# A change to a kernel

A Trainium2 kernel in Tile for eight cores. Each change is traced through the code before it is run; then its result is given, and at the end why.

## The reference

~~~python
import numpy as np
import jax
import jax.numpy as jnp
def _softmax(x, axis=-1):
    return jax.nn.softmax(x, axis=axis)
def _gelu(x):
    return jax.nn.gelu(x, approximate=True)
def _silu(x):
    return jax.nn.silu(x)
def _sigmoid(x):
    return jax.nn.sigmoid(x)
def _layernorm(x, axis=-1, eps=1e-05):
    m = jnp.mean(x, axis=axis, keepdims=True)
    v = jnp.var(x, axis=axis, keepdims=True)
    return (x - m) / jnp.sqrt(v + eps)
def _scatter_add(tgt, idx, src, axis=0):
    return tgt.at[idx].add(src)
def _segment_sum(src, seg, n):
    return jax.ops.segment_sum(src, seg, n)
kernel_name = 'mk_adaln_d1_jaxref_r4_b4c9d0'
def setup_float32(seed: int=0):
    np.random.seed(seed)
    _w = jnp.asarray
    def _L0_attn_setup():
        import jax, jax.numpy as jnp
        import numpy as np
        B, S, D = (2, 512, 256)
        H = 16
        HD = D // H
        WINDOW = 128
        key = jax.random.key(0)
        ks = jax.random.split(key, 9)
        sd = 1.0 / np.sqrt(D)
        return {'x': jax.random.normal(ks[0], (B, S, D), dtype=jnp.float32), 'Wq': jax.random.normal(ks[1], (D, D), dtype=jnp.float32) * sd, 'bq': jnp.zeros((D,), dtype=jnp.float32), 'Wk': jax.random.normal(ks[2], (D, D), dtype=jnp.float32) * sd, 'bk': jnp.zeros((D,), dtype=jnp.float32), 'Wv': jax.random.normal(ks[3], (D, D), dtype=jnp.float32) * sd, 'bv': jnp.zeros((D,), dtype=jnp.float32), 'Wo': jax.random.normal(ks[4], (D, D), dtype=jnp.float32) * sd, 'bo': jnp.zeros((D,), dtype=jnp.float32)}
    _L0_attn_in = _L0_attn_setup()
    def _L0_ffn_setup():
        import jax, jax.numpy as jnp
        import numpy as np
        D_MODEL = 256
        D_FF = 1024
        NUM_EXPERTS = 8
        TOP_K = 2
        SEQ = 256
        BATCH = 2
        key = jax.random.key(0)
        ks = jax.random.split(key, 7)
        s = 0.02
        x = jax.random.normal(ks[0], (SEQ, BATCH, D_MODEL), dtype=jnp.float32)
        gate_w = jax.random.normal(ks[1], (D_MODEL, NUM_EXPERTS), dtype=jnp.float32) * s
        gate_b = jnp.zeros((NUM_EXPERTS,), dtype=jnp.float32)
        W1 = jax.random.normal(ks[2], (NUM_EXPERTS, D_MODEL, D_FF), dtype=jnp.float32) * s
        b1 = jnp.zeros((NUM_EXPERTS, D_FF), dtype=jnp.float32)
        W2 = jax.random.normal(ks[3], (NUM_EXPERTS, D_FF, D_MODEL), dtype=jnp.float32) * s
        b2 = jnp.zeros((NUM_EXPERTS, D_MODEL), dtype=jnp.float32)
        return {'x': x, 'gate_w': gate_w, 'gate_b': gate_b, 'W1': W1, 'b1': b1, 'W2': W2, 'b2': b2}
    _L0_ffn_in = _L0_ffn_setup()
    _L0_c = _w((lambda *s: np.random.randn(*s).astype(np.float32) * 0.05)(1, 256))
    _L0_wmod = _w((lambda *s: np.random.randn(*s).astype(np.float32) * 0.05)(256, 6 * 256) * 256 ** (-0.5))
    _d = {'L0_attn_x': _L0_attn_in['x'], 'L0_attn_Wq': _L0_attn_in['Wq'], 'L0_attn_bq': _L0_attn_in['bq'], 'L0_attn_Wk': _L0_attn_in['Wk'], 'L0_attn_bk': _L0_attn_in['bk'], 'L0_attn_Wv': _L0_attn_in['Wv'], 'L0_attn_bv': _L0_attn_in['bv'], 'L0_attn_Wo': _L0_attn_in['Wo'], 'L0_attn_bo': _L0_attn_in['bo'], 'L0_ffn_gate_w': _L0_ffn_in['gate_w'], 'L0_ffn_gate_b': _L0_ffn_in['gate_b'], 'L0_ffn_W1': _L0_ffn_in['W1'], 'L0_ffn_b1': _L0_ffn_in['b1'], 'L0_ffn_W2': _L0_ffn_in['W2'], 'L0_ffn_b2': _L0_ffn_in['b2'], 'L0_c': _L0_c, 'L0_wmod': _L0_wmod}
    _x0 = _d['L0_attn_x']
    _d['L0_attn_x'] = jax.random.normal(jax.random.fold_in(jax.random.key(0), 1), (1, 4096, 256), dtype=_x0.dtype)
    del _x0
    return _d
def reference_float32(L0_attn_x, L0_attn_Wq, L0_attn_bq, L0_attn_Wk, L0_attn_bk, L0_attn_Wv, L0_attn_bv, L0_attn_Wo, L0_attn_bo, L0_ffn_gate_w, L0_ffn_gate_b, L0_ffn_W1, L0_ffn_b1, L0_ffn_W2, L0_ffn_b2, L0_c, L0_wmod):
    def _L0_attn_ref(x, Wq, bq, Wk, bk, Wv, bv, Wo, bo):
        import jax, jax.numpy as jnp
        import numpy as np
        B, S, D = (2, 512, 256)
        H = 16
        HD = D // H
        WINDOW = 128
        b, s, d = x.shape
        q = (x @ Wq + bq).reshape(b, s, H, HD).transpose(0, 2, 1, 3)
        k = (x @ Wk + bk).reshape(b, s, H, HD).transpose(0, 2, 1, 3)
        v = (x @ Wv + bv).reshape(b, s, H, HD).transpose(0, 2, 1, 3)
        rows = jnp.arange(s)[:, None]
        cols = jnp.arange(s)[None, :]
        mask = cols <= rows + WINDOW
        scores = jnp.einsum('bhqd,bhkd->bhqk', q, k) / jnp.sqrt(jnp.float32(HD))
        scores = jnp.where(mask[None, None], scores, -jnp.inf)
        attn = jax.nn.softmax(scores, axis=-1)
        out = jnp.einsum('bhqk,bhkd->bhqd', attn, v)
        out = out.transpose(0, 2, 1, 3).reshape(b, s, d)
        return out @ Wo + bo
    def _L0_ffn_ref(x, gate_w, gate_b, W1, b1, W2, b2):
        import jax, jax.numpy as jnp
        import numpy as np
        D_MODEL = 256
        D_FF = 1024
        NUM_EXPERTS = 8
        TOP_K = 2
        SEQ = 256
        BATCH = 2
        S, B, D = x.shape
        x_flat = x.reshape(-1, D)
        scores = x_flat @ gate_w + gate_b
        topk_vals, topk_idx = jax.lax.top_k(scores, TOP_K)
        topk_probs = jax.nn.softmax(topk_vals, axis=-1)
        one_hot = jax.nn.one_hot(topk_idx, NUM_EXPERTS, dtype=x.dtype)
        combine = jnp.einsum('tk,tke->te', topk_probs, one_hot)
        h = jax.nn.relu(jnp.einsum('td,edf->etf', x_flat, W1) + b1[:, None, :])
        y = jnp.einsum('etf,efd->etd', h, W2) + b2[:, None, :]
        out = jnp.einsum('te,etd->td', combine, y)
        return out.reshape(S, B, D)
    x = L0_attn_x
    mod = (_silu(L0_c) @ L0_wmod).reshape(L0_c.shape[0], 6, 1, -1)
    sa, ca, ga, sb, cb, gb = (mod[:, 0], mod[:, 1], mod[:, 2], mod[:, 3], mod[:, 4], mod[:, 5])
    ga = (2 * (ga >= 0) - 1) * jnp.maximum(jnp.abs(ga), 0.25)
    gb = (2 * (gb >= 0) - 1) * jnp.maximum(jnp.abs(gb), 0.25)
    h = _layernorm(x, axis=-1) * (1 + ca) + sa
    x = x + ga * _L0_attn_ref(h, L0_attn_Wq, L0_attn_bq, L0_attn_Wk, L0_attn_bk, L0_attn_Wv, L0_attn_bv, L0_attn_Wo, L0_attn_bo)
    h = _layernorm(x, axis=-1) * (1 + cb) + sb
    x = x + gb * _L0_ffn_ref(h, L0_ffn_gate_w, L0_ffn_gate_b, L0_ffn_W1, L0_ffn_b1, L0_ffn_W2, L0_ffn_b2)
    return x
_drawn_inputs = setup_float32
def setup_float32(seed=0):
    import zlib
    import numpy as np
    out = dict(_drawn_inputs(seed))
    spreads = {'L0_attn_bq': (0.0, 0.8),
     'L0_attn_bk': (0.0, 0.8),
     'L0_attn_bv': (0.0, 0.309),
     'L0_attn_bo': (0.0, 0.324),
     'L0_ffn_gate_b': (0.0, 0.419),
     'L0_ffn_b1': (0.0, 0.8),
     'L0_ffn_b2': (0.0, 0.45)}
    factors = {'L0_attn_Wq': 3.056, 'L0_attn_Wk': 3.018, 'L0_attn_Wv': 2.85}
    for name, (base, spread) in spreads.items():
        noise = np.random.default_rng([zlib.crc32(name.encode()), seed]).standard_normal(out[name].shape)
        drawn = base * np.exp(spread * noise) if base else spread * noise
        out[name] = jnp.asarray(drawn.astype(out[name].dtype))
    for name, factor in factors.items():
        out[name] = (out[name] * factor).astype(out[name].dtype)
    return out
def setup_inputs():
    return {k: jnp.asarray(v).astype(jnp.bfloat16) for k, v in setup_float32(0).items()}
def reference(**inputs):
    out = reference_float32(**{k: v.astype(jnp.float32) for k, v in inputs.items()})
    return jax.tree.map(lambda v: v.astype(jnp.bfloat16), out)
~~~

## The kernel

This version passes the check below.

~~~python
import concourse.bass as bass
import concourse.tile as tile
from concourse import mybir
from concourse.kernels.custom_comms.mesh import (
    tile_mesh_allgather_device,
    tile_mesh_alltoall_device,
)
from concourse.masks import make_identity
F32 = mybir.dt.float32
BF = mybir.dt.bfloat16
OP = mybir.AluOpType
AF = mybir.ActivationFunctionType
GROUPS = [list(range(8))]
ALL = ("core_a", "core_b", "hbm")
S, D, HD = 4096, 256, 16
NB = 8
E, FF = 8, 1024
BLK = [(0, 128), (1024, 128), (2048, 128), (3072, 64), (3584, 64)]
SHIFT = 0.25
def input_shard_spec():
    return {
        "L0_attn_Wq": (None, ALL),
        "L0_attn_Wk": (None, ALL),
        "L0_attn_Wv": (None, ALL),
        "L0_attn_bq": (ALL,),
        "L0_attn_bk": (ALL,),
    }
def kernel(tc: tile.TileContext, ins: dict, outs: list) -> None:
    nc = tc.nc
    x = ins["L0_attn_x"]
    out = outs[0]
    pid = nc.sync.partition_id()
    from contextlib import ExitStack
    with ExitStack() as es:
        cst = es.enter_context(tc.sbuf_pool(name="cst", bufs=1))
        wrk = es.enter_context(tc.sbuf_pool(name="wrk", bufs=2))
        ppool = es.enter_context(tc.sbuf_pool(name="ppool", bufs=6))
        post = es.enter_context(tc.sbuf_pool(name="post", bufs=2))
        ps_s = es.enter_context(tc.psum_pool(name="ps_s", bufs=3))
        ps_x = es.enter_context(tc.psum_pool(name="ps_x", bufs=1))
        ps_m = es.enter_context(tc.psum_pool(name="ps_m", bufs=1))
        xt = [cst.tile([128, 4, D], BF, name=f"xt{b}") for b in range(2)]
        xsh = cst.tile([128, 3, D], BF, name="xsh")
        def load_x(b):
            nc.sync.dma_start(out=xt[b][:], in_=x[0, b * 512:(b + 1) * 512, :].rearrange("(t p) d -> p t d", p=128))
        warm = cst.tile([128, 1], F32, name="warm")
        nc.vector.memset(warm[:], 0.0)
        bq_col = cst.tile([128, 1], BF, name="bq_col")
        nc.vector.memset(bq_col[:], 0.0)
        load_x(0)
        wqkv = cst.tile([128, 3, 2, 32], BF, name="wqkv")
        for i, n in enumerate(("Wq", "Wk", "Wv")):
            nc.scalar.dma_start(out=wqkv[:, i], in_=ins["L0_attn_" + n].rearrange("(k p) n -> p k n", p=128))
        c_col = cst.tile([128, 2], BF, name="c_col")
        nc.scalar.dma_start(out=c_col[:], in_=ins["L0_c"][0, :].rearrange("(k p) -> p k", p=128))
        nc.scalar.dma_start(out=bq_col[0:32], in_=ins["L0_attn_bq"].rearrange("(p o) -> p o", o=1))
        nc.scalar.activation(warm[:], warm[:], AF.Exp)
        wmod = cst.tile([128, 2, 1536], BF, name="wmod")
        wmr = ins["L0_wmod"].rearrange("(k p) n -> p k n", p=128)
        nc.sync.dma_start(out=wmod[:, :, 0:512], in_=wmr[:, :, 0:512])
        nc.sync.dma_start(out=xsh[:], in_=x[0, bass.ds(pid * 384 + 1024, 384), :].rearrange("(t p) d -> p t d", p=128))
        load_x(1)
        nc.sync.dma_start(out=wmod[:, :, 512:1536], in_=wmr[:, :, 512:1536])
        wo = cst.tile([128, 2, D], BF, name="wo")
        nc.sync.dma_start(out=wo[:], in_=ins["L0_attn_Wo"].rearrange("(k p) n -> p k n", p=128))
        bv_col = cst.tile([128, 2], BF, name="bv_col")
        nc.sync.dma_start(out=bv_col[:], in_=ins["L0_attn_bv"].rearrange("(k p) -> p k", p=128))
        bo_bc = cst.tile([128, D], BF, name="bo_bc")
        nc.sync.dma_start(out=bo_bc[:], in_=ins["L0_attn_bo"].rearrange("(o n) -> o n", o=1).to_broadcast([128, D]))
        xown = cst.tile([128, 5, D], BF, name="xown")
        nc.vector.memset(xown[64:128, 3:5, :], 0.0)
        for j, (q0, T) in enumerate(BLK):
            nc.sync.dma_start(out=xown[0:T, j], in_=x[0, bass.ds(pid * T + q0, T), :])
        gw = cst.tile([128, 2, E], BF, name="gw")
        nc.sync.dma_start(out=gw[:], in_=ins["L0_ffn_gate_w"].rearrange("(k p) n -> p k n", p=128))
        gb_bc = cst.tile([128, E], BF, name="gb_bc")
        nc.sync.dma_start(out=gb_bc[:], in_=ins["L0_ffn_gate_b"].rearrange("(o n) -> o n", o=1).to_broadcast([128, E]))
        b1r = cst.tile([64, 128], BF, name="b1r")
        nc.sync.dma_start(out=b1r[:], in_=ins["L0_ffn_b1"].rearrange("e (f p) -> (e f) p", p=128))
        b2 = cst.tile([E, D], BF, name="b2")
        nc.sync.dma_start(out=b2[:], in_=ins["L0_ffn_b2"][:, :])
        w2o = cst.tile([128, 8, D], BF, name="w2o")
        nc.sync.dma_start(out=w2o[:], in_=ins["L0_ffn_W2"][bass.ds(pid, 1)].rearrange("o (f p) n -> p (o f) n", p=128))
        b1o = cst.tile([128, 8], BF, name="b1o")
        nc.sync.dma_start(out=b1o[:], in_=ins["L0_ffn_b1"][bass.ds(pid, 1)].rearrange("o (f p) -> p (o f)", p=128))
        w1 = [cst.tile([128, 2, FF], BF, name=f"w1_{e}") for e in range(E)]
        w2 = [cst.tile([128, 8, D], BF, name=f"w2_{e}") for e in range(E)]
        expert_loads = []
        for e in range(E):
            expert_loads.append((w1[e], ins["L0_ffn_W1"][e].rearrange("(k p) n -> p k n", p=128)))
            expert_loads.append((w2[e], ins["L0_ffn_W2"][e].rearrange("(f p) n -> p f n", p=128)))
        def load_expert(after):
            if expert_loads:
                a, src = expert_loads.pop(0)
                nc.gpsimd.tensor_copy(a[0:1, 0, 0:1], after)
                nc.sync.dma_start(out=a[:], in_=src)
        rid = cst.tile([128, 1], mybir.dt.int32, name="rid")
        nc.gpsimd.iota(rid[:], pattern=[[0, 1]], base=0, channel_multiplier=1)
        rb = cst.tile([128, 1], mybir.dt.int32, name="rb")
        nc.vector.tensor_scalar(rb[:], rid[:], 80, None, OP.bitwise_and)
        rbf = cst.tile([128, 1], F32, name="rbf")
        nc.vector.tensor_copy(rbf[:], rb[:])
        n1 = cst.tile([128, 1], F32, name="n1")
        nc.vector.tensor_scalar(n1[:], rbf[:], 16.0, None, OP.is_equal)
        not1 = cst.tile([128, 1], F32, name="not1")
        nc.vector.tensor_scalar(not1[:], n1[:], -1.0, 1.0, OP.mult, OP.add)
        ksh = cst.tile([128, 1], F32, name="ksh")
        nc.vector.tensor_scalar(ksh[:], rbf[:], 80.0, -SHIFT, OP.is_equal, OP.mult)
        sel = cst.tile([128, 2, 2, 2, 16], BF, name="sel")
        wqk = cst.tile([128, 2, 2, 2, 2, 16], BF, name="wqk")
        nc.vector.memset(wqk[:], 0.0)
        nc.vector.memset(sel[:], 0.0)
        ident = cst.tile([128, 128], BF, name="ident")
        make_identity(nc, ident[:])
        zeros = cst.tile([128, 512], BF, name="zeros")
        nc.vector.memset(zeros[:], 0.0)
        mhalf = cst.tile([128, 4], F32, name="mhalf")
        nc.gpsimd.memset(mhalf[:], -0.5)
        vaug = cst.tile([128, 32, 2, 17], BF, name="vaug")
        nc.gpsimd.memset(vaug[:, :, :, 16:17], 1.0)
        b2p = cst.tile([128, D], BF, name="b2p")
        nc.gpsimd.memset(b2p[:], 0.0)
        recs, cTs = [], []
        for j, (q0, T) in enumerate(BLK):
            recs.append(post.tile([128, 8, 32], BF, name=f"rec{j}", bufs=1))
            cTs.append(post.tile([128, 128], BF, name=f"cT{j}", bufs=1))
            nc.gpsimd.memset(cTs[j][:], 0.0)
            if T == 64:
                nc.gpsimd.memset(recs[j][64:128], 0.0)
        def mod_cols(mps, vs):
            for vi, v in enumerate(vs):
                for ch in range(2):
                    col = 2 * vi + ch
                    for k in range(2):
                        nc.tensor.matmul(mps[:, col:col + 1], wmod[:, k, 256 * v + 128 * ch:256 * v + 128 * ch + 128],
                                         sc_c[:, k:k + 1], start=(k == 0), stop=(k == 1))
            mcol = cst.tile([128, 2, 2], F32, name=f"mcol{vs[0]}")
            nc.scalar.activation(mcol[:, 0], mps[:, 0:2], AF.Copy)
            nc.scalar.activation(mcol[:, 1], mps[:, 2:4], AF.Copy, bias=1.0)
            return mcol[:, 0], mcol[:, 1]
        pst = {}
        gates = []
        def post_setup():
            sc_b = cst.tile([128, 2, 128], BF, name="sc_b")
            nc.gpsimd.tensor_copy(sc_b[:], sc_c[:].unsqueeze(2).to_broadcast([128, 2, 128]))
            mps = ps_m.tile([128, 512], F32, name="mm", tag="mm")
            pst["sb"], pst["cb"] = mod_cols(mps, (3, 4))
            yield
            for gi, v in enumerate((2, 5)):
                gps = ps_m.tile([128, 512], F32, name="mm", tag="mm")
                for k in range(2):
                    nc.tensor.matmul(gps[:, 0:D], sc_b[:, k, :], wmod[:, k, 256 * v:256 * v + 256],
                                     start=(k == 0), stop=(k == 1))
                graw = cst.tile([128, D], F32, name=f"graw{gi}")
                nc.vector.tensor_copy(graw[:], gps[:, 0:D])
                sgn = cst.tile([128, D], F32, name=f"sgn{gi}")
                nc.vector.tensor_scalar(sgn[:], graw[:], 0.0, 2.0, OP.is_ge, OP.mult)
                nc.vector.tensor_scalar(sgn[:], sgn[:], -1.0, None, OP.add)
                nc.vector.tensor_tensor(graw[:], graw[:], sgn[:], OP.mult)
                g_ = cst.tile([128, D], F32, name=f"g{gi}")
                nc.vector.scalar_tensor_tensor(g_[:], graw[:], 0.25, sgn[:], OP.max, OP.mult)
                gates.append(g_)
                yield
            ga = gates[0]
            bvb = cst.tile([128, 2, 128], BF, name="bvb")
            nc.gpsimd.tensor_copy(bvb[:], bv_col[:].unsqueeze(2).to_broadcast([128, 2, 128]))
            bps = ps_m.tile([128, 512], F32, name="mm", tag="mm")
            for k in range(2):
                nc.tensor.matmul(bps[:, 0:D], bvb[:, k, :], wo[:, k, :], start=(k == 0), stop=(k == 1))
            boe = cst.tile([128, D], F32, name="boe")
            nc.vector.tensor_tensor(boe[:], bps[:, 0:D], bo_bc[:], OP.add)
            nc.vector.tensor_tensor(boe[:], boe[:], ga[:], OP.mult)
            wog = cst.tile([128, 2, D], BF, name="wog")
            for k in range(2):
                nc.vector.tensor_tensor(wog[:, k], wo[:, k], ga[:], OP.mult)
            xr = cst.tile([128, 5, D], F32, name="xr")
            for j in range(5):
                nc.gpsimd.tensor_tensor(xr[:, j], xown[:, j], boe[:], OP.add)
            yield
            b1ps = ps_m.tile([128, 64], BF, name="mm", tag="mm")
            nc.tensor.transpose(b1ps[:], b1r[:], ident[0:64, 0:64])
            nb1 = cst.tile([128, 64], BF, name="nb1")
            nc.vector.tensor_scalar(nb1[:], b1ps[:], -1.0, None, OP.mult)
            pst["wog"], pst["xr"], pst["nb1"] = wog, xr, nb1
            yield
        X = ps_x.tile([128, 512], F32, name="X")
        XO = X[:, 0:136].rearrange("p (a c) -> p a c", c=17)
        U, W = {}, {}
        hTs = [cst.tile([128, 8, 384], BF, name=f"hTs{k}") for k in range(2)]
        def g_ln(xin, n, hT):
            mv = wrk.tile([128, 4, 2], F32, name="mv", bufs=3)
            for t in range(n):
                st = wrk.tile([128, 6], F32, name="st", bufs=4)
                nc.vector.bn_stats(st[:], xin[:, t, :])
                nc.vector.bn_aggr(mv[:, t, :], st[:])
            ve = wrk.tile([128, 4], F32, name="ve", bufs=3)
            nc.vector.tensor_scalar(ve[:, 0:n], mv[:, 0:n, 1], 1e-5, None, OP.add)
            rs = wrk.tile([128, 4], F32, name="rs", bufs=3)
            nc.gpsimd.tensor_tensor(rs[:, 0:n], ve[:, 0:n], mhalf[:, 0:n], OP.pow)
            yield
            hh = []
            for t in range(n):
                h_ = wrk.tile([128, D], BF, name="hh", bufs=8)
                nc.vector.tensor_scalar(h_[:], xin[:, t, :], mv[:, t, 0:1], rs[:, t:t + 1], OP.subtract, OP.mult)
                hh.append(h_)
            yield
            tp = ps_m.tile([128, 2, 4, 128], BF, name="tp", tag="mm")
            for t in range(n):
                for k in range(2):
                    nc.tensor.transpose(tp[:, k, t, :], hh[t][:, 128 * k:128 * k + 128], ident[:])
            for k in range(2):
                src = tp[:, k, 0:n].rearrange("p a b -> p (a b)")
                if k == 1:
                    nc.scalar.activation(hT[k], src, AF.Identity, scale=ca[:, k:k + 1], bias=sa[:, k:k + 1])
                else:
                    nc.vector.tensor_scalar(hT[k], src, ca[:, k:k + 1], sa[:, k:k + 1], OP.mult, OP.add)
            yield
        def g_share():
            hO = cst.tile([128, 2, 384], BF, name="hO")
            yield from g_ln(xsh, 3, [hO[:, k] for k in range(2)])
            for k in range(2):
                tile_mesh_allgather_device(tc, hTs[k][:], hO[:, k], "R p f -> S p R f", replica_groups=GROUPS, stream="h")
        def g_qkv(b):
            if b < 2:
                hTl = wrk.tile([128, 2, 512], BF, name="hT")
                hT = [hTl[:, k] for k in range(2)]
                yield from g_ln(xt[b], 4, hT)
            else:
                hT = [hTs[k][:].rearrange("p r f -> p (r f)")[:, 512 * (b - 2):512 * (b - 1)] for k in range(2)]
            qk = ps_s.tile([128, 2, 512], F32, name="sp")
            for k in range(2):
                nc.tensor.matmul(qk[:, 0], wqk[:, k].rearrange("p a h s i -> p (a h s i)"), hT[k], start=(k == 0), stop=(k == 1))
            qt_ = wrk.tile([128, 512], F32, name="qt_")
            nc.vector.tensor_scalar(qt_[:], qk[:, 0], n1[:], t1[:], OP.mult, OP.add)
            u = cst.tile([128, 512], BF, name=f"QK{b}")
            nc.vector.scalar_tensor_tensor(u[:], qk[:, 0], b1q[:], qt_[:], OP.add, OP.mult)
            w = cst.tile([128, 512], BF, name=f"KQ{b}")
            nc.vector.tensor_copy(w[0:64], u[64:128])
            nc.vector.tensor_copy(w[64:128], u[0:64])
            U[b], W[b] = u, w
            vp = ps_m.tile([128, 4, 32], F32, name="vp", tag="mm")
            for t in range(4):
                for k in range(2):
                    nc.tensor.matmul(vp[:, t, :], hT[k][:, 128 * t:128 * t + 128], wqkv[:, 2, k, :],
                                     start=(k == 0), stop=(k == 1))
            nc.vector.tensor_copy(vaug[:, 4 * b:4 * b + 4, :, 0:16], vp[:].rearrange("p t (h i) -> p t h i", h=2))
            yield
        den = cst.tile([128, NB, 8], F32, name="den")
        def kslice(g, j):
            return (U if g >= 2 else W)[j // 4][32 * g:32 * g + 32, 128 * (j % 4):128 * (j % 4) + 128]
        def groups(b):
            gs = [(512, [(0, j, 0, 4, j == 4 * b + 1)]) for j in range(4 * b + 2)]
            if b < NB - 1:
                gs.append((512, [(0, 4 * b + 2, 1, 3, True), (384, 4 * b + 4, 3, 1, True)]))
            else:
                gs.append((384, [(0, 4 * b + 2, 1, 3, True)]))
            gs.append((256, [(0, 4 * b + 3, 2, 2, True)]))
            return gs
        def scores(b, grp, par):
            width, segs = grp
            sp = ps_s.tile([128, 2, 512], F32, name="sp")
            for (c0, j, q0, nq, _) in segs:
                for h in range(2):
                    g = h + 2 * par
                    nc.tensor.matmul(sp[:, h, c0:c0 + 128 * nq], kslice(g, j),
                                     (W if g >= 2 else U)[b][32 * g:32 * g + 32, 128 * q0:128 * (q0 + nq)], start=True, stop=True)
            return sp
        def expo(grp, sp):
            width, segs = grp
            p = ppool.tile([128, 2, 512], BF, name="p")
            nc.scalar.activation(p[:, :, 0:width], sp[:, :, 0:width], AF.Exp, scale=0.25)
            for (c0, j, q0, nq, masked) in segs:
                if masked:
                    nc.gpsimd.affine_select(p[:, :, c0:c0 + 128], p[:, :, c0:c0 + 128],
                                            pattern=[[0, 2], [1, 128]], compare_op=OP.is_ge,
                                            fill=0.0, base=0, channel_multiplier=-1)
            return p
        def pv(grp, p):
            for (c0, j, q0, nq, _) in grp[1]:
                for t in range(nq):
                    for h in range(2):
                        nc.tensor.matmul(XO[:, 2 * (q0 + t) + h, :], p[:, h, c0 + 128 * t:c0 + 128 * t + 128],
                                         vaug[:, j, h, :], start=False, stop=False, skip_group_check=True)
        def finish(b):
            oraw = wrk.tile([128, 8, 17], F32, name="oraw")
            nc.vector.tensor_copy(oraw[:], XO)
            if b < NB - 1:
                nc.vector.memset(X[:, 0:136], 0.0)
            nc.vector.tensor_copy(den[:, b, :], oraw[:, :, 16])
            rden = wrk.tile([128, 8], F32, name="rden")
            nc.vector.reciprocal(rden[:], den[:, b, :])
            j = b // 2 if b < 6 else b - 3
            T = BLK[j][1]
            if T == 128:
                if b % 2 == 0:
                    sends[j] = post.tile([128, 8, 32], BF, name=f"send{j}", bufs=1)
                nc.vector.tensor_tensor(
                    sends[j][:, 4 * (b % 2):4 * (b % 2) + 4, :].rearrange("p t (h i) -> p (t h) i", h=2), oraw[:, :, 0:16],
                    rden[:].unsqueeze(2).to_broadcast([128, 8, 16]), OP.mult)
            else:
                sends[j] = post.tile([64, 8, 32], BF, name=f"send{j}", bufs=1)
                for u in range(2):
                    pr = slice(64 * u, 64 * u + 64)
                    for h in range(2):
                        nc.vector.tensor_tensor(
                            sends[j][:].rearrange("p (t u) (h i) -> p t u h i", u=2, h=2)[:, :, u, h, :],
                            oraw[pr].rearrange("p (t h) i -> p t h i", h=2)[:, :, h, 0:16],
                            rden[pr].rearrange("p (t h) -> p t h", h=2)[:, :, h].unsqueeze(2).to_broadcast([64, 4, 16]), OP.mult)
            if T == 64 or b % 2 == 1:
                rec = recs[j]
                tile_mesh_alltoall_device(tc, rec[0:T], sends[j][:], replica_groups=GROUPS, stream="a2a")
        sends = {}
        st_ = [{} for _ in BLK]
        def g_after(j):
            T = BLK[j][1]
            rec = recs[j]
            tp = ps_s.tile([128, 2, 128], BF, name="tp2", tag="sp")
            rv = rec[:].rearrange("p r f -> p (r f)")
            for k in range(2):
                nc.tensor.transpose(tp[:, k, :], rv[:, 128 * k:128 * k + 128], ident[:])
            aT = post.tile([128, 2, 128], BF, name="aT")
            nc.vector.tensor_copy(aT[:], tp[:])
            yield
            wp = ps_m.tile([128, 512], F32, name="mm", tag="mm")
            for k in range(2):
                nc.tensor.matmul(wp[:, 0:D], aT[:, k, :], pst["wog"][:, k, :], start=(k == 0), stop=(k == 1))
            x2 = post.tile([128, D], F32, name=f"x2_{j}", bufs=1)
            nc.vector.tensor_tensor(x2[:], wp[:, 0:D], pst["xr"][:, j], OP.add)
            st = post.tile([128, 6], F32, name="pst")
            nc.vector.bn_stats(st[:], x2[:])
            mv = post.tile([128, 2], F32, name="pmv")
            nc.vector.bn_aggr(mv[:], st[:])
            ve = post.tile([128, 1], F32, name="pve")
            nc.vector.tensor_scalar(ve[:], mv[:, 1:2], 1e-5, None, OP.add)
            rs = post.tile([128, 1], F32, name="prs")
            nc.gpsimd.tensor_tensor(rs[:], ve[:], mhalf[:, 0:1], OP.pow)
            h2 = post.tile([128, D], BF, name="h2")
            nc.vector.tensor_scalar(h2[:], x2[:], mv[:, 0:1], rs[:], OP.subtract, OP.mult)
            yield
            yield
            yield
            tp = ps_s.tile([128, 2, 128], BF, name="tp2", tag="sp")
            for k in range(2):
                nc.tensor.transpose(tp[:, k, :], h2[:, 128 * k:128 * k + 128], ident[:])
            h2T = post.tile([128, 2, 128], BF, name=f"h2T{j}", bufs=1)
            for k in range(2):
                nc.vector.tensor_scalar(h2T[:, k, :], tp[:, k, :], pst["cb"][:, k:k + 1], pst["sb"][:, k:k + 1], OP.mult, OP.add)
            st_[j]["x2"], st_[j]["h2T"] = x2, h2T
            ffn.append(g_moe(j))
            yield
            gp = ps_m.tile([128, 512], F32, name="mm", tag="mm")
            for k in range(2):
                nc.tensor.matmul(gp[:, 0:E], h2T[:, k, :], gw[:, k, :], start=(k == 0), stop=(k == 1))
            gs = post.tile([128, E], F32, name="gs")
            nc.vector.tensor_tensor(gs[:], gp[:, 0:E], gb_bc[:], OP.add)
            m8 = post.tile([128, 8], F32, name="m8")
            i8 = post.tile([128, 8], mybir.dt.uint32, name="i8")
            nc.vector.max(m8[:], gs[:])
            nc.vector.max_index(i8[:], m8[:], gs[:])
            i8f = post.tile([128, 2], F32, name="i8f")
            nc.vector.tensor_copy(i8f[:], i8[:, 0:2])
            dm = post.tile([128, 1], F32, name="dm")
            nc.vector.tensor_tensor(dm[:], m8[:, 1:2], m8[:, 0:1], OP.subtract)
            ex = post.tile([128, 1], F32, name="ex")
            nc.scalar.activation(ex[:], dm[:], AF.Exp)
            pr = post.tile([128, 2], F32, name="pr")
            nc.vector.tensor_scalar(pr[:, 1:2], ex[:], 1.0, None, OP.add)
            nc.vector.reciprocal(pr[:, 0:1], pr[:, 1:2])
            nc.vector.tensor_tensor(pr[:, 1:2], ex[:], pr[:, 0:1], OP.mult)
            cc = post.tile([128, E], F32, name="cc")
            c2 = post.tile([128, E], F32, name="c2")
            nc.vector.tensor_scalar(c2[:], iota8[:], i8f[:, 1:2], pr[:, 1:2], OP.is_equal, OP.mult)
            nc.vector.tensor_scalar(cc[:], iota8[:], i8f[:, 0:1], pr[:, 0:1], OP.is_equal, OP.mult)
            comb = post.tile([128, E], BF, name="comb")
            nc.vector.tensor_tensor(comb[:], cc[:], c2[:], OP.add)
            yield
            yield
            yield
            combB = post.tile([128, E, T], BF, name=f"combB{j}", bufs=1)
            cps = ps_s.tile([128, E, 128], F32, name="cb", tag="sp")
            for e in range(E):
                nc.tensor.matmul(cps[:, e, :], comb[:, e:e + 1].to_broadcast([128, 128]), ident[:], start=True, stop=True)
            nc.vector.tensor_copy(combB[:], cps[:, :, 0:T])
            yield
            cps = ps_m.tile([128, 128], BF, name="cp", tag="mm")
            nc.tensor.transpose(cps[0:E, :], comb[:], ident[:])
            cT = cTs[j]
            nc.vector.tensor_copy(cT[0:E, :], cps[0:E, :])
            st_[j]["combB"] = combB
            yield
        def g_b2p():
            bp = ps_m.tile([128, 512], F32, name="mm", tag="mm")
            for d in range(2):
                for f in range(8):
                    nc.tensor.matmul(bp[:, d:d + 1], w2o[:, f, 128 * d:128 * d + 128], b1o[:, f:f + 1], start=(f == 0), stop=(f == 7))
            bO = post.tile([128, 2], BF, name="bO", bufs=1)
            nc.vector.tensor_copy(bO[:], bp[:, 0:2])
            bT = post.tile([128, E, 2], BF, name="bT", bufs=1)
            tile_mesh_allgather_device(tc, bT[:], bO[:], "R p f -> S p R f", replica_groups=GROUPS, stream="h")
            yield
            yield
            yield
            yield
            bq_ = ps_m.tile([128, D], BF, name="cp", tag="mm")
            for d in range(2):
                nc.tensor.transpose(bq_[0:E, 128 * d:128 * d + 128], bT[:, :, d], ident[:])
            nc.vector.tensor_tensor(b2p[0:E, :], bq_[0:E, :], b2[:], OP.add)
            yield
        ffn = []
        tail = {"on": False, "n": 0}
        def g_moe(j):
            T = BLK[j][1]
            Y = X[:, 256:512] if T == 128 else X[:, 256 + 128 * (j - 3):384 + 128 * (j - 3)]
            nc.vector.memset(Y, 0.0)
            nf = 512 // T
            h2T = st_[j]["h2T"]
            todo = [(e, f0) for e in range(E) for f0 in range(0, 8, nf)]
            wait, pend = [], []
            def up(e, f0):
                if tail["on"] and tail["n"] % 2:
                    hp = ps_s.tile([128, 2, 512], F32, name="sp")[:, 0].rearrange("p (f t) -> p f t", t=T)
                else:
                    hp = ps_m.tile([128, nf, T], F32, name="hp", tag="mm")[:]
                tail["n"] += 1
                for f in range(nf):
                    for k in range(2):
                        nc.tensor.matmul(hp[:, f, :], w1[e][:, k, 128 * (f0 + f):128 * (f0 + f) + 128], h2T[:, k, 0:T],
                                         start=(k == 0), stop=(k == 1))
                hm = post.tile([128, nf, T], BF, name="hm", tag="hm", bufs=4)
                nc.vector.tensor_tensor(hm[:], hp, pst["nb1"][:, 8 * e + f0:8 * e + f0 + nf].unsqueeze(2).to_broadcast([128, nf, T]), OP.max)
                wait.append((e, f0, hm))
            def weigh():
                while wait and "combB" in st_[j]:
                    e, f0, hm = wait.pop(0)
                    hs = post.tile([128, nf, T], BF, name="hs", tag="hs", bufs=5)
                    eng = nc.vector if tail["on"] and tail["n"] % 2 else nc.gpsimd
                    eng.tensor_tensor(hs[:], hm[:], st_[j]["combB"][:, e:e + 1, :].to_broadcast([128, nf, T]), OP.mult)
                    pend.append((e, f0, hs))
            def down(e, f0, hs):
                for f in range(nf):
                    ff = f0 + f
                    if T == 128:
                        nc.tensor.matmul(Y, hs[:, f, :], w2[e][:, ff, :], start=False, stop=False, skip_group_check=True)
                    else:
                        for d in range(2):
                            nc.tensor.matmul(Y[:, T * d:T * d + T], w2[e][:, ff, 128 * d:128 * d + 128], hs[:, f, :],
                                             start=False, stop=False, skip_group_check=True)
            while todo or wait or pend:
                weigh()
                if todo and len(wait) < 3:
                    up(*todo.pop(0))
                    weigh()
                    yield
                if len(pend) > 2 or (pend and not todo):
                    down(*pend.pop(0))
                yield
            x2, cT = st_[j]["x2"], cTs[j]
            if T == 128:
                nc.tensor.matmul(Y, cT[:], b2p[:], start=False, stop=False, skip_group_check=True)
            else:
                for d in range(2):
                    nc.tensor.matmul(Y[:, T * d:T * d + T], b2p[:, 128 * d:128 * d + 128], cT[:, 0:T],
                                     start=False, stop=False, skip_group_check=True)
            x3 = post.tile([T, D], BF, name=f"x3_{j}", bufs=1)
            t_ = post.tile([T, D], F32, name="fin")
            if T == 128:
                nc.vector.tensor_tensor(t_[:], Y, gates[1][:], OP.mult)
            else:
                yT = post.tile([128, 2, T], BF, name="yT")
                nc.vector.tensor_copy(yT[:], Y.rearrange("p (d t) -> p d t", d=2))
                yp = ps_m.tile([T, D], BF, name="cp", tag="mm")
                for d in range(2):
                    nc.tensor.transpose(yp[:, 128 * d:128 * d + 128], yT[:, d, :], ident[:])
                nc.vector.tensor_tensor(t_[:], yp[:], gates[1][0:T], OP.mult)
            nc.vector.tensor_tensor(x3[:], t_[:], x2[0:T], OP.add)
            ev = post.tile([T, 8, D], BF, name=f"ev{j}", tag="ev", bufs=2)
            tile_mesh_allgather_device(tc, ev[:], x3[:], "R p f -> S p R f", replica_groups=GROUPS, stream="out")
            q0 = BLK[j][0]
            nc.sync.dma_start(out=out[0, q0:q0 + 8 * T, :].rearrange("(r p) d -> p r d", p=T), in_=ev[:])
            yield
        iota8i = cst.tile([128, E], mybir.dt.int32, name="iota8i")
        nc.gpsimd.iota(iota8i[:], pattern=[[1, E]], base=0, channel_multiplier=0)
        iota8 = cst.tile([128, E], F32, name="iota8")
        nc.vector.tensor_copy(iota8[:], iota8i[:])
        def step(lst):
            while lst:
                try:
                    next(lst[0])
                    return True
                except StopIteration:
                    lst.pop(0)
            return False
        qkv = [g_qkv(b) for b in range(NB)]
        sh = g_share()
        with tc.manual_schedule(engines={mybir.EngineType.PE, mybir.EngineType.DVE}):
            nc.tensor.matmul(X[:], zeros[:, 0:128], zeros[:], start=True, stop=False, skip_group_check=True)
            next(qkv[0])
            th = cst.tile([128, 2], F32, name="th")
            nc.scalar.activation(th[:], c_col[:], AF.Tanh, scale=0.5)
            sg = cst.tile([128, 2], F32, name="sg")
            nc.vector.tensor_scalar(sg[:], th[:], 0.5, 0.5, OP.mult, OP.add)
            sc_c = cst.tile([128, 2], BF, name="sc_c")
            nc.vector.tensor_tensor(sc_c[:], sg[:], c_col[:], OP.mult)
            mps = ps_m.tile([128, 512], F32, name="mm", tag="mm")
            sa, ca = mod_cols(mps, (0, 1))
            hi = "p (h i) -> p h i"
            nc.vector.tensor_copy(sel[:, 0], ident[:, 0:32].rearrange(hi, h=2).unsqueeze(2).to_broadcast([128, 2, 2, 16]))
            for k in range(2):
                nc.gpsimd.tensor_copy(wqk[:, k, 1, :, 0, :], wqkv[:, 1, k, :].rearrange(hi, h=2))
                nc.vector.tensor_copy(wqk[:, k, 0], wqkv[:, 0, k, :].rearrange(hi, h=2).unsqueeze(2).to_broadcast([128, 2, 2, 16]))
            bqp = ps_m.tile([128, 512], F32, name="mm", tag="mm")
            nc.tensor.matmul(bqp[:, 0:1], sel[:].rearrange("p a h s i -> p (a h s i)"), bq_col[:], start=True, stop=True)
            b1q = cst.tile([128, 1], F32, name="b1q")
            nc.vector.tensor_tensor(b1q[:], bqp[:, 0:1], ksh[:], OP.add)
            t1 = cst.tile([128, 1], F32, name="t1")
            nc.vector.scalar_tensor_tensor(t1[:], b1q[:], n1[:], not1[:], OP.mult, OP.add)
            next(qkv[0])
            next(sh)
            next(qkv[0])
            next(sh)
            for _ in qkv[0]:
                pass
            for _ in sh:
                pass
            next(qkv[1])
        with tc.manual_schedule(engines={mybir.EngineType.PE}):
            qq = [qkv[1]]
            chains = []
            low = [post_setup(), g_b2p()]
            cyc = 0
            prev = None
            waiting = []
            for b in range(NB):
                if b < NB - 2:
                    qq.append(qkv[b + 2])
                gs = groups(b)
                for ci in range(0, len(gs), 2):
                    if b == 0 and ci == 2:
                        while len(qq) == 2:
                            step(qq)
                    ga, gb = gs[ci], gs[ci + 1]
                    sa_ = scores(b, ga, 0)
                    sb_ = scores(b, gb, 1)
                    pa = expo(ga, sa_)
                    pb = expo(gb, sb_)
                    load_expert(pa[0:1, 0, 0:1])
                    load_expert(pb[0:1, 0, 0:1]) if cyc >= 6 else None
                    if cyc < 67:
                        step(ffn)
                    if prev:
                        pv(prev[1], prev[2])
                        pv(prev[3], prev[4])
                    for w_ in list(waiting):
                        if cyc >= w_[0]:
                            chains.append(w_[1])
                            waiting.remove(w_)
                    step(chains) or step(low)
                    if prev:
                        if prev[0] != b:
                            finish(prev[0])
                            pb_ = prev[0]
                            if pb_ in (1, 3, 5, 6):
                                waiting.append((cyc + 3, g_after(pb_ // 2 if pb_ < 6 else pb_ - 3)))
                    if cyc < 67:
                        step(ffn)
                        if len(ffn) > 1:
                            step(ffn)
                    step(qq) or step(chains) or step(low)
                    prev = (b, ga, pa, gb, pb)
                    cyc += 1
            pv(prev[1], prev[2])
            pv(prev[3], prev[4])
            finish(NB - 1)
            tail["on"] = True
            while step(chains):
                step(ffn)
                step(ffn)
            while step(ffn):
                pass
            def warm_pe(n):
                wt = ps_s.tile([128, 2, 512], F32, name="sp")
                for i in range(n):
                    nc.tensor.matmul(wt[:, 0], zeros[:, 0:128], zeros[:], start=True, stop=True)
            warm_pe(4)
            last = [g_after(4)]
            while step(last):
                if step(ffn):
                    step(ffn)
                else:
                    warm_pe(3)
            while step(ffn):
                pass
~~~

## The check

Each version is built for the chip and then run in the instruction-level simulator with its race detector on. The run must end, and the outputs must be finite and agree with the reference within bounds. A version can fail by a data race, a semaphore race, a deadlock, NaN or inf, wrong values, a read of memory that it has not written, or a refusal by the build. The simulator fills memory that was never written with NaN and refuses most reads of bytes that still belong to an earlier tile. Tile gives a tile its slot at its first write; tiles of one tag take their slots in the order in which the code first writes them, while other ready work may be reordered; a deadlock over slots is found when the kernel is built.

## Change 1, to the kernel above

~~~diff
--- before.py
+++ after.py
@@ -15,7 +15,9 @@
 S, D, HD = 4096, 256, 16
 NB = 8
 E, FF = 8, 1024
-BLK = [(0, 128), (1024, 128), (2048, 128), (3072, 64), (3584, 64)]
+BLK = [(0, 64), (512, 64), (1024, 128), (2048, 128), (3072, 64), (3584, 64)]
+JOF = [next(j for j, (q0, T) in enumerate(BLK) if q0 <= 512 * b < q0 + 8 * T) for b in range(NB)]
+PART = [(512 * b - BLK[JOF[b]][0]) // 512 for b in range(NB)]
 SHIFT = 0.25
 def input_shard_spec():
     return {
@@ -67,8 +69,10 @@
         nc.sync.dma_start(out=bv_col[:], in_=ins["L0_attn_bv"].rearrange("(k p) -> p k", p=128))
         bo_bc = cst.tile([128, D], BF, name="bo_bc")
         nc.sync.dma_start(out=bo_bc[:], in_=ins["L0_attn_bo"].rearrange("(o n) -> o n", o=1).to_broadcast([128, D]))
-        xown = cst.tile([128, 5, D], BF, name="xown")
-        nc.vector.memset(xown[64:128, 3:5, :], 0.0)
+        xown = cst.tile([128, len(BLK), D], BF, name="xown")
+        for j, (q0, T) in enumerate(BLK):
+            if T == 64:
+                nc.gpsimd.memset(xown[64:128, j], 0.0)
         for j, (q0, T) in enumerate(BLK):
             nc.sync.dma_start(out=xown[0:T, j], in_=x[0, bass.ds(pid * T + q0, T), :])
         gw = cst.tile([128, 2, E], BF, name="gw")
@@ -79,7 +83,7 @@
         nc.sync.dma_start(out=b1r[:], in_=ins["L0_ffn_b1"].rearrange("e (f p) -> (e f) p", p=128))
         b2 = cst.tile([E, D], BF, name="b2")
         nc.sync.dma_start(out=b2[:], in_=ins["L0_ffn_b2"][:, :])
-        w2o = cst.tile([128, 8, D], BF, name="w2o")
+        w2o = post.tile([128, 8, D], BF, name="w2o", tag="ev", bufs=2)
         nc.sync.dma_start(out=w2o[:], in_=ins["L0_ffn_W2"][bass.ds(pid, 1)].rearrange("o (f p) n -> p (o f) n", p=128))
         b1o = cst.tile([128, 8], BF, name="b1o")
         nc.sync.dma_start(out=b1o[:], in_=ins["L0_ffn_b1"][bass.ds(pid, 1)].rearrange("o (f p) -> p (o f)", p=128))
@@ -151,9 +155,9 @@
                 for k in range(2):
                     nc.tensor.matmul(gps[:, 0:D], sc_b[:, k, :], wmod[:, k, 256 * v:256 * v + 256],
                                      start=(k == 0), stop=(k == 1))
-                graw = cst.tile([128, D], F32, name=f"graw{gi}")
+                graw = cst.tile([128, D], F32, name=f"graw{gi}", tag="graw")
                 nc.vector.tensor_copy(graw[:], gps[:, 0:D])
-                sgn = cst.tile([128, D], F32, name=f"sgn{gi}")
+                sgn = cst.tile([128, D], F32, name=f"sgn{gi}", tag="sgn")
                 nc.vector.tensor_scalar(sgn[:], graw[:], 0.0, 2.0, OP.is_ge, OP.mult)
                 nc.vector.tensor_scalar(sgn[:], sgn[:], -1.0, None, OP.add)
                 nc.vector.tensor_tensor(graw[:], graw[:], sgn[:], OP.mult)
@@ -173,8 +177,8 @@
             wog = cst.tile([128, 2, D], BF, name="wog")
             for k in range(2):
                 nc.vector.tensor_tensor(wog[:, k], wo[:, k], ga[:], OP.mult)
-            xr = cst.tile([128, 5, D], F32, name="xr")
-            for j in range(5):
+            xr = cst.tile([128, len(BLK), D], F32, name="xr")
+            for j in range(len(BLK)):
                 nc.gpsimd.tensor_tensor(xr[:, j], xown[:, j], boe[:], OP.add)
             yield
             b1ps = ps_m.tile([128, 64], BF, name="mm", tag="mm")
@@ -186,7 +190,7 @@
         X = ps_x.tile([128, 512], F32, name="X")
         XO = X[:, 0:136].rearrange("p (a c) -> p a c", c=17)
         U, W = {}, {}
-        hTs = [cst.tile([128, 8, 384], BF, name=f"hTs{k}") for k in range(2)]
+        hTs = cst.tile([128, 8, 2, 384], BF, name="hTs")
         def g_ln(xin, n, hT):
             mv = wrk.tile([128, 4, 2], F32, name="mv", bufs=3)
             for t in range(n):
@@ -215,21 +219,55 @@
                 else:
                     nc.vector.tensor_scalar(hT[k], src, ca[:, k:k + 1], sa[:, k:k + 1], OP.mult, OP.add)
             yield
+        def g_ln_act(xin, n, hT):
+            scr = wrk.tile([128, D], BF, name="scr", bufs=1)
+            sm = wrk.tile([128, 4], F32, name="sm", bufs=1)
+            for t in range(n):
+                nc.scalar.activation(scr[:], xin[:, t, :], AF.Copy, accum_out=sm[:, t:t + 1])
+            nm = wrk.tile([128, 4], F32, name="nm", bufs=1)
+            nc.gpsimd.tensor_scalar(nm[:], sm[:], -1.0 / D, 0.0, OP.mult, OP.add)
+            sq = wrk.tile([128, 4], F32, name="sq", bufs=1)
+            for t in range(n):
+                nc.scalar.activation(scr[:], xin[:, t, :], AF.Square, bias=nm[:, t:t + 1], accum_out=sq[:, t:t + 1])
+            ve = wrk.tile([128, 4], F32, name="ve", bufs=3)
+            nc.gpsimd.tensor_scalar(ve[:], sq[:], 1.0 / D, 1e-5, OP.mult, OP.add)
+            rs = wrk.tile([128, 4], F32, name="rs", bufs=3)
+            nc.gpsimd.tensor_tensor(rs[:], ve[:], mhalf[:], OP.pow)
+            nb = wrk.tile([128, 4], F32, name="nb", bufs=1)
+            nc.gpsimd.tensor_tensor(nb[:], nm[:], rs[:], OP.mult)
+            hh = []
+            for t in range(n):
+                h_ = wrk.tile([128, D], BF, name="hh", bufs=8)
+                nc.scalar.activation(h_[:], xin[:, t, :], AF.Identity, scale=rs[:, t:t + 1], bias=nb[:, t:t + 1])
+                hh.append(h_)
+            yield
+            tp = ps_m.tile([128, 2, 4, 128], BF, name="tp", tag="mm")
+            for t in range(n):
+                for k in range(2):
+                    nc.tensor.transpose(tp[:, k, t, :], hh[t][:, 128 * k:128 * k + 128], ident[:])
+            for k in range(2):
+                nc.vector.tensor_scalar(hT[k], tp[:, k, 0:n].rearrange("p a b -> p (a b)"), ca[:, k:k + 1], sa[:, k:k + 1], OP.mult, OP.add)
+            yield
         def g_share():
             hO = cst.tile([128, 2, 384], BF, name="hO")
             yield from g_ln(xsh, 3, [hO[:, k] for k in range(2)])
-            for k in range(2):
-                tile_mesh_allgather_device(tc, hTs[k][:], hO[:, k], "R p f -> S p R f", replica_groups=GROUPS, stream="h")
+            tile_mesh_allgather_device(tc, hTs[:].rearrange("p r k f -> p r (k f)"), hO[:].rearrange("p k f -> p (k f)"),
+                                       "R p f -> S p R f", replica_groups=GROUPS, stream="h")
         def g_qkv(b):
             if b < 2:
                 hTl = wrk.tile([128, 2, 512], BF, name="hT")
-                hT = [hTl[:, k] for k in range(2)]
-                yield from g_ln(xt[b], 4, hT)
+                yield from (g_ln if b == 0 else g_ln_act)(xt[b], 4, [hTl[:, k] for k in range(2)])
+                parts = [(0, 512)]
+                hT = lambda k, c0, c1: hTl[:, k, c0:c1]
             else:
-                hT = [hTs[k][:].rearrange("p r f -> p (r f)")[:, 512 * (b - 2):512 * (b - 1)] for k in range(2)]
+                o = 512 * (b - 2)
+                cut = 384 - o % 384
+                parts = [(0, cut), (cut, 512)]
+                hT = lambda k, c0, c1: hTs[:, (o + c0) // 384, k, (o + c0) % 384:(o + c0) % 384 + c1 - c0]
             qk = ps_s.tile([128, 2, 512], F32, name="sp")
-            for k in range(2):
-                nc.tensor.matmul(qk[:, 0], wqk[:, k].rearrange("p a h s i -> p (a h s i)"), hT[k], start=(k == 0), stop=(k == 1))
+            for c0, c1 in parts:
+                for k in range(2):
+                    nc.tensor.matmul(qk[:, 0, c0:c1], wqk[:, k].rearrange("p a h s i -> p (a h s i)"), hT(k, c0, c1), start=(k == 0), stop=(k == 1))
             qt_ = wrk.tile([128, 512], F32, name="qt_")
             nc.vector.tensor_scalar(qt_[:], qk[:, 0], n1[:], t1[:], OP.mult, OP.add)
             u = cst.tile([128, 512], BF, name=f"QK{b}")
@@ -241,7 +279,7 @@
             vp = ps_m.tile([128, 4, 32], F32, name="vp", tag="mm")
             for t in range(4):
                 for k in range(2):
-                    nc.tensor.matmul(vp[:, t, :], hT[k][:, 128 * t:128 * t + 128], wqkv[:, 2, k, :],
+                    nc.tensor.matmul(vp[:, t, :], hT(k, 128 * t, 128 * t + 128), wqkv[:, 2, k, :],
                                      start=(k == 0), stop=(k == 1))
             nc.vector.tensor_copy(vaug[:, 4 * b:4 * b + 4, :, 0:16], vp[:].rearrange("p t (h i) -> p t h i", h=2))
             yield
@@ -289,13 +327,13 @@
             nc.vector.tensor_copy(den[:, b, :], oraw[:, :, 16])
             rden = wrk.tile([128, 8], F32, name="rden")
             nc.vector.reciprocal(rden[:], den[:, b, :])
-            j = b // 2 if b < 6 else b - 3
+            j, part = JOF[b], PART[b]
             T = BLK[j][1]
             if T == 128:
-                if b % 2 == 0:
+                if part == 0:
                     sends[j] = post.tile([128, 8, 32], BF, name=f"send{j}", bufs=1)
                 nc.vector.tensor_tensor(
-                    sends[j][:, 4 * (b % 2):4 * (b % 2) + 4, :].rearrange("p t (h i) -> p (t h) i", h=2), oraw[:, :, 0:16],
+                    sends[j][:, 4 * part:4 * part + 4, :].rearrange("p t (h i) -> p (t h) i", h=2), oraw[:, :, 0:16],
                     rden[:].unsqueeze(2).to_broadcast([128, 8, 16]), OP.mult)
             else:
                 sends[j] = post.tile([64, 8, 32], BF, name=f"send{j}", bufs=1)
@@ -306,7 +344,7 @@
                             sends[j][:].rearrange("p (t u) (h i) -> p t u h i", u=2, h=2)[:, :, u, h, :],
                             oraw[pr].rearrange("p (t h) i -> p t h i", h=2)[:, :, h, 0:16],
                             rden[pr].rearrange("p (t h) -> p t h", h=2)[:, :, h].unsqueeze(2).to_broadcast([64, 4, 16]), OP.mult)
-            if T == 64 or b % 2 == 1:
+            if 64 * (part + 1) == T:
                 rec = recs[j]
                 tile_mesh_alltoall_device(tc, rec[0:T], sends[j][:], replica_groups=GROUPS, stream="a2a")
         sends = {}
@@ -410,7 +448,7 @@
         tail = {"on": False, "n": 0}
         def g_moe(j):
             T = BLK[j][1]
-            Y = X[:, 256:512] if T == 128 else X[:, 256 + 128 * (j - 3):384 + 128 * (j - 3)]
+            Y = X[:, 256:512] if T == 128 else X[:, 256 + 128 * (j % 2):384 + 128 * (j % 2)]
             nc.vector.memset(Y, 0.0)
             nf = 512 // T
             h2T = st_[j]["h2T"]
@@ -515,6 +553,7 @@
             t1 = cst.tile([128, 1], F32, name="t1")
             nc.vector.scalar_tensor_tensor(t1[:], b1q[:], n1[:], not1[:], OP.mult, OP.add)
             next(qkv[0])
+            next(qkv[1])
             next(sh)
             next(qkv[0])
             next(sh)
@@ -522,9 +561,10 @@
                 pass
             for _ in sh:
                 pass
-            next(qkv[1])
+            for _ in qkv[1]:
+                pass
         with tc.manual_schedule(engines={mybir.EngineType.PE}):
-            qq = [qkv[1]]
+            qq = []
             chains = []
             low = [post_setup(), g_b2p()]
             cyc = 0
@@ -535,16 +575,13 @@
                     qq.append(qkv[b + 2])
                 gs = groups(b)
                 for ci in range(0, len(gs), 2):
-                    if b == 0 and ci == 2:
-                        while len(qq) == 2:
-                            step(qq)
                     ga, gb = gs[ci], gs[ci + 1]
                     sa_ = scores(b, ga, 0)
                     sb_ = scores(b, gb, 1)
                     pa = expo(ga, sa_)
                     pb = expo(gb, sb_)
                     load_expert(pa[0:1, 0, 0:1])
-                    load_expert(pb[0:1, 0, 0:1]) if cyc >= 6 else None
+                    load_expert(pb[0:1, 0, 0:1]) if cyc >= 3 else None
                     if cyc < 67:
                         step(ffn)
                     if prev:
@@ -559,8 +596,8 @@
                         if prev[0] != b:
                             finish(prev[0])
                             pb_ = prev[0]
-                            if pb_ in (1, 3, 5, 6):
-                                waiting.append((cyc + 3, g_after(pb_ // 2 if pb_ < 6 else pb_ - 3)))
+                            if 64 * (PART[pb_] + 1) == BLK[JOF[pb_]][1]:
+                                waiting.append((cyc + 3, g_after(JOF[pb_])))
                     if cyc < 67:
                         step(ffn)
                         if len(ffn) > 1:
@@ -582,7 +619,7 @@
                 for i in range(n):
                     nc.tensor.matmul(wt[:, 0], zeros[:, 0:128], zeros[:], start=True, stop=True)
             warm_pe(4)
-            last = [g_after(4)]
+            last = [g_after(len(BLK) - 1)]
             while step(last):
                 if step(ffn):
                     step(ffn)
~~~

### Trace

1. Hunks in order. BLK becomes six blocks, T = 64, 64, 128, 128, 64, 64, with `JOF` and `PART` as lookups. `xown` and `xr` grow to six rows, and the zero fill moves to GpSimd. `w2o` moves to pool `post`, tag "ev", two slots. `graw` and `sgn` each share one slot. `hTs` becomes one tile [128, 8, 2, 384] filled by one allgather. `g_ln_act` (ScalarE layernorm) is new, for b = 1. `g_qkv` splits its moving operand in parts. `finish` and the trigger for `g_after` use `JOF`/`PART`. `Y` uses `j % 2`. `qkv[1]` is drained before the main loop, `qq` starts empty, expert loads double from cycle 3, and the last block is `len(BLK) - 1`.

2. Tables. `JOF` for b = 0..7 is 0, 1, 2, 2, 3, 3, 4, 5, and `PART` is 0, 0, 0, 1, 0, 1, 0, 0. The test `64 * (PART + 1) == T` holds at b = 0, 1, 3, 5, 6, 7. Six sends, one per block; correct.

3. Do the `g_qkv` parts stay inside one rank's 384 columns? For b = 2, o = 0, cut = 384: rank 0 takes 0..383, rank 1 takes 0..127. For b = 4, o = 1024, cut = 384 - 256 = 128: rank 2 from 256 for 128 columns, then 1152 // 384 = 3 from 0 for 384. For b = 7, o = 2560, cut = 128, then rank 7 for 384, the last. V tiles are 128 wide at multiples of 128, so none crosses. Both parts write one PSUM bank, but the first part finishes k = 0, 1 before the second starts, and the Trainium skill's page on PSUM says `first_mm` clears bits and not data. Closed.

4. Operands of `g_ln_act`. ScalarE reads SBUF with [128, 1] bias and scale; all four columns of `sm` and `sq` are written, since n = 4. GpSimd touches only SBUF. `nm` is minus the mean, `Square` with that bias sums to variance times D, and `nb` is -mean·rs. The value is right. `ca` and `sa` are read only after `mod_cols` has set them. Tag "hh" has eight slots: four for b = 0, four for b = 1, then three for the share reuse slots whose transposes are issued by the preceding `next(qkv[0])`. No cycle.

5. Slot "ev": `w2o` is 8·256·2 = 4096 B, equal to `ev`. `w2o` takes one slot, `ev0` the other, `ev1` follows the release of `w2o` by the matmuls of `g_b2p`. When are those issued relative to the blocks, now that block 0 is ready far earlier? This needs the loop by hand. Cycles per b are 2b + 2: b = 0 has 0–1, b = 1 has 2–5, b = 2 has 6–11, b = 3 has 12–19.

6. Steps of `low`. `post_setup` has five yields; `g_b2p` yields four times and then does `nc.vector.tensor_tensor(b2p[0:E, :], bq_[0:E, :], b2[:], OP.add)` in its fifth step.
   Cycle 0: low step 1; the end goes to `qkv[2]`. Cycle 1: steps 2 and 3 (`qkv[2]` is exhausted). Cycle 2: step 4 (`wog`, `xr`), `finish(0)`, waiting until 5; the end goes to `qkv[3]`. Cycle 3: step 5, then `post_setup` ends and `g_b2p` step 1. Cycle 4: `g_b2p` steps 2 and 3.
   Cycle 5: `g_after(0)` enters `chains`, and `step(chains) or step(low)` no longer reaches `low`. `pst["wog"]` exists, so no missing key.

7. Steps of `g_after(0)`: cycle 5 gives 1, 2; cycle 6 gives 3 (the end is `qkv[4]`) and `finish(1)` sets waiting at 9; cycle 7 gives 4, 5, the fifth appending `g_moe(0)`; cycle 8 gives 6, 7; cycle 9 gives 8, 9 and adds `g_after(1)` to `chains`; cycle 10 gives 10, which sets `combB`, then the list pops and `g_after(1)` takes its step 1. `chains` was never empty.
   `g_after(1)`: cycle 11 gives 2, 3; cycle 12 gives 4 (the end is `qkv[5]`); cycle 13 gives 5 (appends `g_moe(1)`) and 6; cycle 14 gives 7, 8; cycle 15 gives 9, 10. At cycle 16 it is exhausted, and only then does `low` get `g_b2p` step 4, with step 5 at that cycle's end.

8. Does `g_moe(0)` read `b2p` before that? With T = 64, nf = 8, so `todo` holds eight items, half of what T = 128 needs. Steps, two per cycle from cycle 8:
   cycles 8, 9, 10: up 1, up 2, up 3, each followed by an idle yield; `combB` is set in cycle 10.
   cycle 11: weigh to three pending, up 4, then down (three left). Cycle 12: up 5, down.
   cycle 13: up 6, down, and as `len(ffn) > 1` now holds, a third step: up 7.
   cycle 14: down, up 8, down; `todo` empty, three pending. Cycle 15: three downs, none pending.
   cycle 16: the first `step(ffn)` leaves the loop and issues `nc.tensor.matmul(Y[:, T * d:T * d + T], b2p[:, 128 * d:128 * d + 128], cT[:, 0:T], ...)`.
   That call stands above `step(chains) or step(low)` in the loop body.

9. So block 0's read of `b2p` is written in the program before the add that fills rows 0..7. What does it read? `nc.gpsimd.memset(b2p[:], 0.0)` at setup, so zeros: written memory, no NaN. Tile orders by program order, so the later add merely waits for this read; no race either. Rows 0..511 of the output lose the whole term cT·b2p.

10. Size of the loss. `b2p` is b2 plus b1·W2, the latter needed because the kernel uses max(h, -b1) in place of relu(h + b1). b2 spreads 0.45; b1·W2 spreads about 0.8·0.02·32 = 0.5. Together about 0.68, times the top-two mix (about 0.75), times a gate of magnitude at least 0.25: about 0.13 per element over an eighth of the rows, far above bf16 rounding. Block 1 ends later than cycle 16, since its first up follows at that point, and it gets the filled `b2p`.

11. Remaining places. Y for j = 0 and 1 uses columns 256..383 and 384..511, and j = 2 resets 256..511 only after `g_moe(1)` leaves `ffn`; fine. Expert loads: three by cycle 2, two per cycle afterwards, the sixteenth at cycle 9, while up 8 comes at cycle 14; fine. `graw1` takes its slot after the last read of `graw0`, earlier in code. Space: six-block growth of roughly 5 KiB against 4096 + 2048 B given back; no overflow.

12. Weighing: the only fault found is certain on every schedule, as it is fixed in trace order: block 0's bias matmul precedes the fill of `b2p`. Nothing traced stops the build or yields NaN before it. The forecast is finite output that is wrong in the first 512 rows; the remaining doubt is whether the bounds tolerate that error.

Verdict before the run: it gives wrong values (chance of passing: 7 in 100).

### Result

The version gave wrong values.

~~~text
AssertionError: relative error 3.927014e-02 > 2e-2
assert 0.03927013895441345 < 0.02
~~~

## Trying a fix

Steps 8 and 9 found it: `g_moe(0)` multiplies by `b2p` at cycle 16 before `g_b2p` fills it. Step 10's 0.13, over an eighth of the rows, is about 0.046 overall, the scale of 0.03927 against 2e-2. The fifth step of `g_b2p` must be written earlier.

~~~diff
--- before.py
+++ after.py
@@ -592,4 +592,6 @@
                             chains.append(w_[1])
                             waiting.remove(w_)
+                    if cyc > 11:
+                        step(low)
                     step(chains) or step(low)
                     if prev:
~~~

`low` has `g_b2p` steps 4 and 5 left; they now come at cycles 12 and 13, so the add precedes block 0's read at cycle 16. The `cp` tile is written and read within one step, so the single `mm` slot sees no cycle, and the gather was issued at cycle 3. No tile is added. What remains is a second, smaller numeric fault under the first one; the error's size argues against it. Chance of passing: 91 in 100.

The patched version passed the check.

The pass confirms that block 0's rows now receive the filled `b2p`. The patch cures the fault at the issue order, and every part of the change stays. TensorE's fixed order now places the transposes of `bT` at cycle 13. The literal 11 still rests on hand counting; draining `low` before the bias matmul in `g_moe` would tie the order to the data. The patched version was not run on a chip.

## Why change 1 failed

The deciding rule is Tile's: it tracks dependencies in program order, so a write that stands after a read waits for that read and never feeds it.

In the passing kernel only the step counts kept the same lines in the right order: block 0 spanned `(0, 128)`, `finish(0)` completed no block, `g_after(0)` started at cycle 9, and `g_b2p` ended in cycle 5. A chip would run the failing program and lose the same term (not run).

The trace in hindsight. The forecast was right, by the real cause. Steps 6 to 9 decided it, and their counts of `low`, `g_after(0)`, `g_after(1)` and `g_moe(0)` hold when recounted. The run settled step 12's open doubt: the bounds do not tolerate the loss. Step 10's estimate fits the size of the reported error. Step 11's space sum was formed only roughly, and the result shows that the build accepted it. No second fault was named, and the pass of the patched version shows none within the check's bounds.

To carry over. When a change shifts the steps of any generator in a hand-stepped schedule, recount the cycle of each producer against its first consumer's issue, since a buffer zeroed at setup hides the missing write from race and NaN checks.
